# A change to a kernel

A Trainium2 kernel in raw Bass. Each change is traced through the code before it is run; then its result is given, and at the end why.

## The inputs

From the reference program:

~~~python
kernel_name = 'mk_flamingo_gated_d2_seqx_r4_8abd23'
~~~

The reference program's inputs, by name, type and shape:

~~~text
x: float32 [4, 1024, 256]
ctx_1024: float32 [4, 77, 256]
mask_BxS2_bk0: bool [4, 77]
g_xattn: float32 [2]
g_ffn: float32 [2]
L0_xattn_Wq: float32 [256, 256]
L0_xattn_bq: float32 [256]
L0_xattn_Wk: float32 [256, 256]
L0_xattn_bk: float32 [256]
L0_xattn_Wv: float32 [256, 256]
L0_xattn_bv: float32 [256]
L0_xattn_Wo: float32 [256, 256]
L0_xattn_bo: float32 [256]
L0_ffn_router_weight: float32 [8, 256]
L0_ffn_gate_up_proj: float32 [8, 256, 256]
L0_ffn_down_proj: float32 [8, 256, 128]
L0_ffn_shared_gate_w: float32 [512, 256]
L0_ffn_shared_up_w: float32 [512, 256]
L0_ffn_shared_down_w: float32 [256, 512]
L0_ffn_shared_expert_gate_w: float32 [1, 256]
L1_xattn_W_Q: float32 [256, 1024]
L1_xattn_W_K: float32 [256, 1024]
L1_xattn_W_V: float32 [256, 1024]
L1_xattn_W_O: float32 [1024, 256]
L1_ffn_gate_w: float32 [32, 256]
L1_ffn_w_gate_up: float32 [32, 256, 256]
L1_ffn_w_down: float32 [32, 128, 256]
L1_ffn_shared_w_gate_up: float32 [256, 256]
L1_ffn_shared_w_down: float32 [128, 256]
~~~

## The kernel

This version passes the check below. Parts that the changes do not touch are left out, as marked.

~~~python
from contextlib import ExitStack
import numpy as np
import concourse.bass as bass
from concourse import mybir
ALU = mybir.AluOpType
ACT = mybir.ActivationFunctionType
AX = mybir.AxisListType
F32 = mybir.dt.float32
BF16 = mybir.dt.bfloat16
I32 = mybir.dt.int32
F32R = mybir.dt.float32r
P = 128
B, L, D = 4, 1024, 256
S = 77
T = B * L
TILES = T // P
CHUNK = 512
CT = CHUNK // P
CHUNKS = T // CHUNK
KD = D // P
# ... lines 21 to 31 left out
HS = H1 * S
EPS = 1e-5
E1, K1, CAP = 32, 4, 256
SLOTS = E1 * CAP
CHOSEN = 16384
SLOT0 = CHOSEN + CAP
ROW = 292
# ... lines 39 to 44 left out
def want(eng, sem, value):
    if isinstance(value, int) and value <= 0:
        return
    eng.wait_ge(sem, value)
# ... lines 49 to 54 left out
class Chain:
# ... lines 56 to 72 left out
    def need(self, count):
        wait_apart(self.eng, self.sem, count, self.passed)
    def __call__(self, ins):
        self.need(self.mark(ins))
def build(nc, io):
    root = ExitStack()
    with root:
# ... lines 80 to 83 left out
        bank = root.enter_context(nc.psum_tensor("bank", [P, 8, 512], F32))
        x = sb("x_res", [P, TILES, D])
        ident = sb("ident", [P, P])
# ... lines 87 to 164 left out
        def normalise_job(dve, c):
# ... lines 166 to 168 left out
            rows = rows_of(c).rearrange("p (t k) w -> p t k w", k=K0)
            for t in range(CT):
                src = x[:, c * CT + t, :].rearrange("p (a n) -> p a n", a=1).broadcast_to([P, K0, D])
                dve.tensor_scalar(rows[:, t, :, 0:D], src, mv[:, c % 2, t, 0:1], rstd[:, c % 2, t:t + 1],
                                  ALU.subtract, ALU.mult).then_inc(ln_xn, 1)
        def transposes_job(pe, c):
# ... lines 175 to 177 left out
            for t in range(CT):
                for k in range(KD):
                    last = pe.transpose(bank[:, k, t * P:(t + 1) * P], rows_of(c)[:, K0 * t, k * P:(k + 1) * P], ident[:])
            last.then_inc(ln_T, 1)
        def ln_transpose_job(pe, q, par):
            pe.wait_ge(ln_xn, 4 * q + 4)
            want(pe, ln_xT, 2 * q)
            for t in range(CT):
                for k in range(KD):
                    last = pe.transpose(bank[:, k, t * P:(t + 1) * P], xn[:, par, t, k * P:(k + 1) * P], ident[:])
# ... lines 188 to 193 left out
        with one:
# ... lines 195 to 250 left out
            with nc.Block() as block:
# ... lines 252 to 327 left out
                def _(pool):
                    pool.memset(ident[:], 0.0).then_inc(ident_zero, 1)
# ... lines 330 to 333 left out
                    pool.affine_select(out=ident[:], in_=ident[:], compare_op=ALU.not_equal, fill=1.0, base=0,
# ... lines 335 to 351 left out
                def _(act):
# ... lines 353 to 361 left out
                    def scores(c):
# ... lines 363 to 391 left out
                    for c in range(CHUNKS):
                        scores(c)
# ... lines 394 to 465 left out
                def _(pe):
# ... lines 467 to 500 left out
                    def scores(c):
# ... lines 502 to 515 left out
                    def fold_heads(m):
# ... lines 517 to 520 left out
                        for i in range(KD):
# ... lines 522 to 524 left out
                            for hh, rows in enumerate(heads):
                                pe.matmul(bank[:, FOLD[i][hh], 0:BS], wqT1[rows, m % NH, i * P:(i + 1) * P], kT1[rows, m % 2, :],
                                          start=True, stop=True).then_inc(f1_mm, 1)
                        for i in range(B // 2):
                            want(pe, f1_out, 8 * m + 2 * i + 2)
                            for b in range(2):
                                at = slice((2 * i + b) * S, (2 * i + b + 1) * S)
                                for hh, rows in enumerate(heads):
                                    half = pe.matmul(bank[0:S, FOLD[i][hh], b * D:(b + 1) * D], vT1[rows, m % 2, at],
                                                     wo1[rows, m % NH, :], start=True, stop=True)
# ... lines 535 to 544 left out
                    def correlation():
# ... lines 546 to 551 left out
                        for c in range(8):
                            last = pe.transpose(bank[0:B, c // 4, (c % 4) * P:(c % 4 + 1) * P], sumU[:, c, :], ident[:])
# ... lines 554 to 556 left out
                    for c in range(CHUNKS):
                        if c + 1 < CHUNKS:
                            ln_transpose_job(pe, c + 1, (c + 1) % 2)
                        scores(c)
# ... lines 561 to 582 left out
        def load_scores(sp, b, to):
            for low, src in enumerate((wqk_hi_d, wqk_lo_d)):
                sp.dma_start(to[:, low * KD * HS:(low + 1) * KD * HS].bitcast(F32).rearrange("p (k n) -> p k n", k=KD),
                             src[b].rearrange("(k p) n -> p k n", p=P)).then_inc(wqk_in, 16)
        two = ExitStack()
        with two:
# ... lines 589 to 606 left out
            outrow0 = sb("outrow0", [P, TILES * K0], I32, at=two)
# ... lines 608 to 618 left out
            selb = sb("selb", [P, TILES, E0], BF16, at=two)
            cum0 = sb("cum0", [P, TILES + 1, E0], BF16, at=two)
# ... lines 621 to 705 left out
            def parts(q, wqk, vwo, at):
# ... lines 707 to 712 left out
                if j < 5:
                    rows = slice((j - 3) * CHUNK, (j - 2) * CHUNK)
                    return [(vwo[b, rows, :].rearrange("(j p) n -> p j n", p=P), at.rearrange("p (j n) -> p j n", n=D))]
# ... lines 716 to 719 left out
            with nc.Block() as block:
                @block.sync
                def _(sp):
# ... lines 723 to 766 left out
                    for e in range(E0):
                        first = sp.value_load(clrtab[0:1, e:e + 1], min_val=0, max_val=PAD0 - 2 * P)
                        clear_rows0(bass.ds(first, 2 * P))
# ... lines 770 to 792 left out
                def _(pool):
# ... lines 794 to 810 left out
                    pool.iota(outrow0[:], pattern=[[K0 * P, TILES], [1, K0]], base=0, channel_multiplier=K0).then_inc(consts0, 1)
# ... lines 812 to 824 left out
                    def dispatch(c, j):
# ... lines 826 to 839 left out
                    for c in range(-1, CHUNKS - 2):
# ... lines 841 to 845 left out
                        if c >= 0:
                            dispatch(c, 0)
                            dispatch(c, 1)
                        low_part(c + 1, 0)
                        if c >= 0:
                            dispatch(c, 2)
                        low_part(c + 1, 1)
                        if c >= 0:
                            dispatch(c, 3)
# ... lines 855 to 857 left out
                    for j in range(CT):
                        dispatch(c, j)
                    for j in range(CT):
                        dispatch(c + 1, j)
# ... lines 862 to 872 left out
                def _(act):
# ... lines 874 to 909 left out
                    def normalise(a):
# ... lines 911 to 914 left out
                        rows = rows_of(a).rearrange("p (t k) w -> p t k w", k=K0)
                        for t in range(CT):
                            src = x[:, a * CT + t, :].rearrange("p (a n) -> p a n", a=1).broadcast_to([P, K0, D])
                            act.activation(rows[:, t, :, 0:D], src, ACT.Identity, scale=rstd[:, par, t:t + 1],
# ... lines 919 to 995 left out
                def _(dve):
# ... lines 997 to 1007 left out
                    def route(c):
# ... lines 1009 to 1024 left out
                        step.need(chosen)
# ... lines 1026 to 1033 left out
                        step.need(chosen_too)
# ... lines 1035 to 1044 left out
                    def weigh(c):
# ... lines 1046 to 1050 left out
                        step.need(both)
# ... lines 1052 to 1058 left out
                        step.need(slots)
                        dve.tensor_copy(place0[:, c % 3, :], slotk0[:])
                        rows = rows_of(c)
                        dve.tensor_copy(rows[:, :, D:D + 1].bitcast(I32),
# ... lines 1063 to 1065 left out
                        dve.tensor_reduce(rows[:, :, D + 1:D + 2].rearrange("p r a -> p (r a)"),
# ... lines 1067 to 1120 left out
                    def block_table():
# ... lines 1122 to 1126 left out
                        step.need(began)
# ... lines 1128 to 1220 left out
                def _(pe):
                    def product3(to, a_hi, a_lo, b_hi, b_lo, start, stop):
                        pe.matmul(to, a_hi, b_hi, start=start, stop=False)
                        pe.matmul(to, a_hi, b_lo, start=False, stop=False)
                        return pe.matmul(to, a_lo, b_hi, start=False, stop=stop)
# ... lines 1226 to 1240 left out
                    def ranks(c):
                        pe.wait_ge(rank_ready, RANK + c + 1)
                        tiles = slice(c * CT, (c + 1) * CT)
                        to = bank[:, 1, 0:CT * E0]
                        pe.matmul(to, tri0[:], selb[:, tiles, :].rearrange("p t e -> p (t e)"), start=True, stop=False)
                        pe.matmul(to, allone0[:], cum0[:, tiles, :].rearrange("p t e -> p (t e)"), start=False, stop=True)\
                          .then_inc(rank_mm, 1)
                        if c == CHUNKS - 1:
                            pe.matmul(bank[:, 1, CT * E0:CT * E0 + E0], allone0[:], cum0[:, TILES, :], start=True, stop=True)\
                              .then_inc(rank_mm, 1)
                    def gate_up(c, u, half):
                        g = SU * c + u
                        free, done, to = ((sg_ready, gate_mm, 4), (prod_ready, up_mm, 6))[half]
                        want(pe, free, g - 1)
                        cols = slice((2 * u + half) * P, (2 * u + half + 1) * P)
                        for k in range(KD):
                            last = product3(bank[:, to + u % 2, :], shared_hi[:, k, cols], shared_lo[:, k, cols],
# ... lines 1258 to 1316 left out
                    def block_rows(s):
                        pe.wait_ge(in_x[s % NX], XIN[s % NX] + 16 * (s // NX + 1))
                        want(pe, ln_xT, XT + s - 1 if s > 1 else 0)
                        for b in range(2):
                            for k in range(KD):
                                last = pe.transpose(bank[:, s % 2, (k * 2 + b) * P:(k * 2 + b + 1) * P],
                                                    x_rows(s)[:, b, k * P:(k + 1) * P], ident[:])
# ... lines 1324 to 1336 left out
                    def block_hidden(s):
                        pe.wait_ge(prod_ready, U0 + s + 1)
                        pe.wait_ge(lo_ready, U0 + s - 1)
                        for b in range(2):
                            last = pe.transpose(bank[:, 6 + s % 2, b * P:(b + 1) * P], prod0[:, s % 2, b * P:(b + 1) * P], ident[:])
# ... lines 1342 to 1372 left out
        xbT = sb("xbT", [P, KD, T], at=late)
        JC = -(-HS // P)
        JL = HS - (JC - 1) * P
# ... lines 1376 to 1389 left out
        def shared_up_job(pe, c):
# ... lines 1391 to 1393 left out
            for half in range(2):
                for k in range(KD):
                    last = pe.matmul(bank[:, at + half, :], sgu[:, k, half * P:(half + 1) * P],
                                     xbT[:, k, c * CHUNK:(c + 1) * CHUNK], start=k == 0, stop=k == KD - 1)
# ... lines 1398 to 1422 left out
        with three:
            SPLIT = [(0, 6), (6, 6), (12, 4)]
            HP = SPLIT[2][0]
            values0 = sb("even_values", [P, 2 * JC * D], F32R, at=three)
            values1 = sb("odd_values", [P, 2 * JC * D], F32R, at=three)
# ... lines 1428 to 1430 left out
            def vwo_part(b, low):
                return (values0, values1)[b % 2][:, low * JC * D:(low + 1) * JC * D]
            wr1 = sb("wr1", [P, KD, E1], at=three)
            tri = sb("tri", [P, P], BF16, at=three)
            allone = sb("allone", [P, P], BF16, at=three)
            ones1 = sb("ones1", [P, E1], at=three)
            full = sb("full", [P, E1], at=three)
            outrow = sb("outrow", [P, TILES], I32, at=three)
            y0 = xbT[:, KD - 1, T - CT * K0 * D:].rearrange("p (n k d) -> p n k d", n=CT, k=K0)
            ln = {}
            for s in "ab":
                ln[s] = dict(bst=sb(f"bst_{s}", [P, 2, 6], at=three), mv=sb(f"mv_{s}", [P, 2, 2], at=three),
                             veps=sb(f"veps_{s}", [P, 2, 1], at=three), rstd=sb(f"rstd_{s}", [P, 2, 1], at=three),
                             summed=sem(f"{s}_summed"), stats=sem(f"{s}_stats"), eps=sem(f"{s}_eps"),
# ... lines 1445 to 1449 left out
            rows = sb("rows", [P, 3, ROW], at=three)
            att = sb("att", [P, 2, HS], at=three)
            attT_hi = sb("attT_hi", [P, JC * P], F32R, at=three)
            attT_lo = sb("attT_lo", [P, JC * P], F32R, at=three)
# ... lines 1454 to 1457 left out
            tk = sb("tk", [P, 2, E1], at=three)
            ew = sb("ew", [P, 2, E1], at=three)
            mselb = sb("mselb", [P, 2, E1], BF16, at=three)
            cum = sb("cum", [P, 2, E1], BF16, at=three)
            ws1 = sb("ws1", [P, 2, 2], at=three)
            wn = sb("wn", [P, 2, E1], at=three)
            far = sb("far", [P, 2, E1], at=three)
            slot = sb("slot", [P, 2, E1], at=three)
            place = sb("place", [P, 3, 8], I32, at=three)
            logits1 = bank[:, 7, 256:256 + E1]
            w3_in, vwo_in = sem("w3_in"), sem("vwo_in")
# ... lines 1469 to 1471 left out
            a_xn, a_T, a_xT = sem("a_xn"), sem("a_T"), sem("a_xT")
            e_mm, mx_ready, exp_done, att_ready = sem("e_mm"), sem("mx_ready"), sem("exp_done"), sem("att_ready")
            at_T, at_out, av_mm, av_added = sem("at_T"), sem("at_out"), sem("av_mm"), sem("av_added")
            b_xn, b_T, b_xT = sem("b_xn"), sem("b_T"), sem("b_xT")
            r_mm, top_ready, ngm_ready, ew_ready, msel_ready = (sem("r_mm"), sem("top_ready"), sem("ngm_ready"),
                                                            sem("ew_ready"), sem("msel_ready"))
            pos_mm, pos_read, place_ready = sem("pos_mm"), sem("pos_read"), sem("place_ready")
# ... lines 1479 to 1484 left out
            def steps_pipelined(first, step_fn):
                first()
                for n in range(TILES + 3):
                    step_fn(n, n % 2, n < TILES, 1 <= n <= TILES, 2 <= n < TILES + 2, 3 <= n)
# ... lines 1489 to 1492 left out
        with four:
# ... lines 1494 to 1504 left out
            other = sb("other_sum", [P, TILES, D], at=four)
            other_in, other_base = first_in, [at + 16 for at in first_base]
            def rows_part(sums, q, chunks=1):
                return sums[0:T, :].rearrange("(c p j) d -> p c (j d)", p=P, j=CT)[:, q:q + chunks, :]
# ... lines 1509 to 1529 left out
            def experts_pipelined(step_fn):
# ... lines 1531 to 1535 left out
                for s in range(3, E1 + 2):
                    step_fn(s, s % NB, s < E1, s <= E1, True)
            with nc.Block() as block:
                @block.sync
                def _(sp):
# ... lines 1541 to 1543 left out
                    def load_values(b):
                        for low, src in enumerate((vwo_hi_d, vwo_lo_d)):
                            w = vwo_part(b, low)
                            sp.dma_start(w[:, 0:(JC - 1) * D].bitcast(F32).rearrange("p (j n) -> p j n", n=D),
                                         src[b, 0:(JC - 1) * P, :].rearrange("(j p) n -> p j n", p=P)).then_inc(vwo_in, 16)
                            sp.dma_start(w[0:JL, (JC - 1) * D:].bitcast(F32), src[b, (JC - 1) * P:HS, :]).then_inc(vwo_in, 16)
# ... lines 1550 to 1556 left out
                    sp.dma_start(wr1[:], io["wr1"].rearrange("(k p) n -> p k n", p=P)).then_inc(w3_in, 16)
                    sp.dma_start(sgu[:], io["sgu1"].rearrange("(k p) n -> p k n", p=P)).then_inc(w3_in, 16)
                    sp.dma_start(sdn[:], io["sd1"]).then_inc(w3_in, 16)
                    for n in range(TILES):
# ... lines 1561 to 1564 left out
                        if n % 8 == 4 and b < B:
                            want(sp, av_mm, 8 * (b - 1))
                            load_values(b)
                        if n == TILES - NB:
                            for e in range(NB):
                                load_expert(e, in4[e])
                        if n > TILES - NB:
                            for e in AHEAD[3 * (n - TILES + NB - 1):3 * (n - TILES + NB)]:
                                load_expert(e, ahead_in)
                        sp.wait_ge(av_added, n + 1)
# ... lines 1575 to 1579 left out
                    for i in range(3):
                        sp.wait_ge(sent[i], 16 * K1 * len(range(i, TILES, 3)))
                    for e in range(NB):
                        load_rows(e)
                    for e in range(NB, E1):
# ... lines 1585 to 1590 left out
                    sp.wait_ge(added4[0], 16 * BLK * (E1 // 2))
# ... lines 1592 to 1594 left out
                def _(pool):
# ... lines 1596 to 1603 left out
                    def rstd(s, n, par):
                        r = ln[s]
                        pool.wait_ge(r["stats"], n + 1)
# ... lines 1607 to 1614 left out
                    def first():
                        pool.memset(xa[:, :, D - 1:D], 1.0).then_inc(c3, 1)
                        rstd("a", 0, 0)
                        pool.memset(tri[:], 1.0).then_inc(c3_zero, 1)
                        pool.memset(allone[:], 1.0).then_inc(c3, 1)
                        pool.iota(cum[:, 0, :], pattern=[[CAP // P, E1]], base=CAP // P, channel_multiplier=0,
                                  allow_small_or_imprecise_dtypes=True).then_inc(c3, 1)
                        pool.memset(rows[:], 0.0).then_inc(c3, 1)
                        pool.iota(outrow[:], pattern=[[P, TILES]], base=0, channel_multiplier=1).then_inc(c3, 1)
                        pool.memset(ones1[:], 1.0).then_inc(c3, 1)
                        pool.iota(full[:], pattern=[[CAP, E1]], base=SLOT0 + CAP, channel_multiplier=0,
                                  allow_small_or_imprecise_dtypes=True).then_inc(c3, 1)
                        pool.wait_ge(c3_zero, 1)
                        pool.affine_select(out=tri[:], in_=tri[:], compare_op=ALU.is_ge, fill=0.0, base=0,
                                           pattern=[[1, P]], channel_multiplier=-1).then_inc(c3_zero, 1)
                        pool.wait_ge(c3_zero, 2)
                        pool.affine_select(out=tri[:], in_=tri[:], compare_op=ALU.not_equal, fill=float(CHOSEN), base=0,
                                           pattern=[[1, P]], channel_multiplier=-1).then_inc(c3, 1)
                    def step(n, par, scores, values, routes, dispatch):
                        if scores and n + 1 < TILES:
                            rstd("a", n + 1, 1 - par)
                        if routes:
# ... lines 1637 to 1643 left out
                        if dispatch:
                            pool.wait_ge(place_ready, n - 2)
                            for k in range(K1):
                                pool.indirect_dma_start(
                                    slots_d, bass.IndirectOffsetOnAxis(ap=place[:, n % 3, k:k + 1], axis=0),
                                    rows[:, n % 3, :], None, bounds_check=SLOT0 + SLOTS - 1, oob_is_err=False)\
                                    .then_inc(sent[n % 3], 16)
                    steps_pipelined(first, step)
                    pool.iota(spare[:], pattern=[[P, BLK]], base=T, channel_multiplier=1).then_inc(spare_ready, 1)
                    pool.wait_ge(out_stored, 16 * TILES)
                    for e in range(E1):
# ... lines 1655 to 1662 left out
                    pool.wait_ge(added4[1], 16 * BLK * (E1 // 2))
                    for q in range(CHUNKS):
                        pool.wait_ge(summed, q + 1)
                        pool.dma_start(rows_part(out, q), places(x, q), accum_op=ALU.add).then_inc(merged, 16)
                    pool.wait_ge(merged, 16 * CHUNKS)
                @block.scalar
                def _(act):
                    def evict_a(n, par):
                        act.wait_ge(a_T, n + 1)
                        want(act, e_mm, 3 * (n - 1))
                        act.activation(xa_hi[:, par, :], bank[:, 6, D:2 * D], ACT.Copy).then_inc(a_hi, 1)
                    def norm_a(n, par):
                        act.wait_ge(ln["a"]["ready"], n + 1)
                        want(act, a_T, n - 1)
                        act.activation(xa[:, par, 0:D - 1], x[:, n, 0:D - 1], ACT.Identity, scale=ln["a"]["rstd"][:, par, :],
                                       bias=shift[:, par, :]).then_inc(a_xn, 1)
                    def first():
                        norm_a(0, 0)
                        evict_a(0, 0)
                    def evict_att(n, g):
                        act.wait_ge(at_T, 3 * n + (g + 1))
                        want(act, av_mm, n)
                        if g < 2:
                            act.activation(attT_hi[:, 4 * g * P:4 * (g + 1) * P], bank[:, 3 + g, :], ACT.Copy).then_inc(at_hi, 1)
                        else:
                            act.activation(attT_hi[:, 8 * P:9 * P], bank[:, 3, 0:P], ACT.Copy)
                            act.activation(attT_hi[0:JL, 9 * P:10 * P], bank[0:JL, 3, P:2 * P], ACT.Copy).then_inc(at_hi, 1)
                    def exps(n, par, a):
                        h0, count = SPLIT[a]
                        act.wait_ge(mx_ready, 3 * n + a + 1)
                        if a == 0:
                            want(act, last_ready, n - 1)
                        for i in range(count):
                            h = h0 + i
                            last = act.activation(att[:, par, h * S:(h + 1) * S], bank[:, a, i * S:(i + 1) * S], ACT.Exp,
                                                  scale=-1.0, bias=mx[:, par, h:h + 1], accum_out=den[:, par, 0, h:h + 1])
                        last.then_inc(exp_done, 1)
                    def step(n, par, scores, values, routes, dispatch):
                        if scores and n + 1 < TILES:
                            norm_a(n + 1, 1 - par)
                        if values:
                            evict_att(n - 1, 0)
                        if scores:
                            exps(n, par, 0)
                        if values:
                            evict_att(n - 1, 1)
                        if routes:
                            act.wait_ge(b_T, n - 1)
                            act.activation(xbT[:, :, (n - 2) * P:(n - 1) * P], bank[:, 5, D:2 * D].rearrange("p (k t) -> p k t", k=KD),
                                           ACT.Copy).then_inc(b_xT, 1)
                        if values:
                            evict_att(n - 1, 2)
                        if scores and n + 1 < TILES:
                            evict_a(n + 1, 1 - par)
                        if scores:
                            exps(n, par, 1)
                        if routes:
                            act.wait_ge(top_ready, n - 1)
                            act.activation(ngm[:, par, :], t8[:, par, 0:1], ACT.Copy, scale=-1.0).then_inc(ngm_ready, 1)
                        if scores:
                            exps(n, par, 2)
                        if routes:
                            act.wait_ge(ngm_ready, n - 1)
                            act.wait_ge(msel_ready, n - 1)
                            act.activation(ew[:, par, :], logits1, ACT.Exp, bias=ngm[:, par, :]).then_inc(ew_ready, 1)
                    steps_pipelined(first, step)
                    for c in range(EARLY_SHARED):
                        shared_silu_job(act, c)
                    def step(s, j, transposed, hidden, output):
                        if hidden:
                            act.wait_ge(g_mm, s)
                            want(act, g_hid, s - 2)
                            act.activation(sgE[:, (j + 1) % 2, :], bank[:, 2 + (j + 1) % 2, 0:CAP], ACT.Silu)\
                               .then_inc(g_silu, 1)
                        if transposed:
                            act.wait_ge(g_T, s + 1)
                            want(act, g_mm, s - 1)
                            act.activation(xgT[:, j % 2, :, :].rearrange("p k t -> p (k t)"), bank[:, j % 2, :],
                                           ACT.Copy).then_inc(g_xT, 1)
                        if shared_at(s, 0) is not None:
                            shared_silu_job(act, shared_at(s, 0))
                    experts_pipelined(step)
                    for c in range(BEHIND_SHARED, CHUNKS):
                        shared_silu_job(act, c)
                @block.vector
                def _(dve):
                    chain = Chain(dve, d3, passed)
                    def experts_added(n):
                        if n < CT:
                            dve.wait_ge(first_in[n], first_base[n] + 16)
                            for k in range(K0):
                                chain(dve.tensor_tensor(tile(n), tile(n), y0[:, n, k, :], ALU.add))
                        elif n % CT == 0:
                            c = n // CT
                            dve.wait_ge(chunk_in[c], chunk_base[c] + 32)
                    def sums(s, n, par):
                        dve.bn_stats(ln[s]["bst"][:, par, :], tile(n)).then_inc(ln[s]["summed"], 1)
                    def stats(s, n, par):
                        dve.wait_ge(ln[s]["summed"], n + 1)
                        dve.bn_aggr(ln[s]["mv"][:, par, :], ln[s]["bst"][:, par, :]).then_inc(ln[s]["stats"], 1)
                    def largest(n, par, a):
                        h, count = SPLIT[a]
                        dve.wait_ge(e_mm, 3 * n + a + 1)
                        want(dve, exp_done, 3 * n - 5 + a)
                        e = bank[:, a, 0:count * S].rearrange("p (h s) -> p h s", s=S)
                        dve.tensor_reduce(mx[:, par, h:h + count], e, AX.X, ALU.min).then_inc(mx_ready, 1)
                    def low_a(n, par):
                        dve.wait_ge(a_hi, n + 1)
                        want(dve, e_mm, 3 * (n - 1))
                        dve.tensor_tensor(xa_lo[:, par, :], bank[:, 6, D:2 * D], xa_hi[:, par, :].bitcast(F32), ALU.subtract)\
                           .then_inc(a_xT, 1)
                    def low_att(n, g):
                        dve.wait_ge(at_hi, 3 * n + (g + 1))
                        want(dve, av_mm, n)
                        for j, w, p1 in ((4 * g, 4, P),) if g < 2 else ((8, 1, P), (9, 1, JL)):
                            cols = slice(j * P, (j + w) * P)
                            at = (j - 4 * g) % 4 * P
                            last = dve.tensor_tensor(attT_lo[0:p1, cols], bank[0:p1, 3 + g % 2, at:at + w * P],
                                                     attT_hi[0:p1, cols].bitcast(F32), ALU.subtract)
                        last.then_inc(at_out, 1)
                    def inverse(n, par, h0, h1, groups):
                        dve.wait_ge(exp_done, 3 * n + groups)
                        return chain.mark(dve.reciprocal(den[:, par, 1, h0:h1], den[:, par, 0, h0:h1]))
                    def scale_heads(par, h0, h1):
                        heads = att[:, par, h0 * S:h1 * S].rearrange("p (h s) -> p h s", s=S)
                        over = den[:, par, 1, h0:h1].rearrange("p (h a) -> p h a", a=1).broadcast_to([P, h1 - h0, S])
                        return dve.tensor_tensor(heads, heads, over, ALU.mult)
                    def norm_b(n, par):
                        want(dve, sent[n % 3], 16 * K1 * (n // 3))
                        dve.tensor_copy(rows[:, n % 3, D:D + 1].bitcast(I32), outrow[:, n:n + 1])
                        dve.wait_ge(ln["b"]["ready"], n + 1)
                        want(dve, b_T, n - 1)
                        dve.tensor_scalar(rows[:, n % 3, 0:D], tile(n), ln["b"]["mv"][:, par, 0:1], ln["b"]["rstd"][:, par, :],
                                          ALU.subtract, ALU.mult).then_inc(b_xn, 1)
                    def first():
                        experts_added(0)
                        sums("a", 0, 0)
                        stats("a", 0, 0)
                        experts_added(1)
                        sums("a", 1, 1)
                        stats("a", 1, 1)
                        dve.wait_ge(c3, 8)
                        low_a(0, 0)
                    def step(n, par, scores, values, routes, dispatch):
                        m, mp, r = n - 3, 1 - par, n - 2
                        ahead = scores and n + 1 < TILES
                        later = scores and n + 2 < TILES
                        added = 2 <= n < TILES + 2
# ... lines 1811 to 1837 stand in the diff
                            largest(n, par, 1)
                        if later:
                            experts_added(n + 2)
                            dve.wait_ge(a_xn, n + 1)
                            sums("a", n + 2, par)
                        if scores:
                            largest(n, par, 2)
                        if later:
                            stats("a", n + 2, par)
                        if values:
                            low_att(n - 1, 1)
# ... lines 1849 to 1854 stand in the diff
                            dve.wait_ge(top_ready, r + 1)
                            chain(dve.memset(t8[:, par, K1:8], SENTINEL))
                            took = chain.mark(dve.match_replace(tk[:, par, :], t8[:, par, :], logits1, NEG))
                            chain.need(took)
# ... lines 1859 to 1868 stand in the diff
                            scale_heads(par, HP, H1).then_inc(last_ready, 1)
                        if routes:
                            dve.wait_ge(ew_ready, r + 1)
                            weight = chain.mark(dve.scalar_tensor_tensor(wn[:, par, :], tk[:, par, :], NEG, ew[:, par, :],
                                                                         ALU.is_equal, ALU.mult, accum_out=ws1[:, par, 0:1]))
                            chain.need(weight)
                            weight = chain.mark(dve.reciprocal(ws1[:, par, 1:2], ws1[:, par, 0:1]))
                            chain.need(weight)
                            chain.mark(dve.scalar_tensor_tensor(rows[:, r % 3, D + 1:D + 1 + E1], wn[:, par, :], ws1[:, par, 1:2],
                                                                tg[:, 3:4].broadcast_to([P, E1]), ALU.mult, ALU.mult))
                    steps_pipelined(first, step)
                    for c in range(EARLY_SHARED):
                        shared_hidden_job(dve, c)
                    dve.wait_ge(out_stored, 16 * TILES)
                    for c in range(EARLY_SHARED):
                        shared_out_job(dve, c)
                    def step(s, j, transposed, hidden, output):
                        if hidden:
                            dve.wait_ge(g_silu, s)
                            want(dve, g_down, s - 2)
                            dve.tensor_tensor(hidT[:, (j + 1) % 2, :], sgE[:, (j + 1) % 2, :],
                                              bank[:, 2 + (j + 1) % 2, CAP:2 * CAP], ALU.mult).then_inc(g_hid, 1)
                        if output:
                            m = (j - 2) % NY
                            dve.wait_ge(g_down, s - 1)
                            for b in range(BLK):
                                last = dve.tensor_scalar(y[:, m, b, :], bank[:, 4 + j % 2, b * D:(b + 1) * D],
                                                         xg[:, (j - 2) % NB, b, D + s - 1:D + s], None, ALU.mult)
                            last.then_inc(g_y, 1)
                        if transposed:
                            dve.wait_ge(in4[j], expert_arrived(s))
                            want(dve, added4[j % 2], 16 * BLK * ((s - NY) // 2 + 1))
                            dve.tensor_tensor(target[:, j % NY, :], xg[:, j, :, D:D + 1].bitcast(I32)
                                              .rearrange("p b a -> p (b a)"), spare[:], ALU.min).then_inc(targets, 1)
                        if shared_at(s, 0) is not None:
                            shared_hidden_job(dve, shared_at(s, 0))
                        if shared_at(s, 1) is not None:
                            shared_out_job(dve, shared_at(s, 1))
                    dve.wait_ge(spare_ready, 1)
                    experts_pipelined(step)
                    for c in range(BEHIND_SHARED, CHUNKS + 1):
                        if c < CHUNKS:
                            shared_hidden_job(dve, c)
                        if c > BEHIND_SHARED:
                            shared_out_job(dve, c - 1)
                    for q in range(CHUNKS):
                        dve.wait_ge(other_in[q // 2], other_base[q // 2] + 16)
                        dve.wait_ge(sh_out, SH + q + 1)
                        dve.tensor_tensor(x[:, q * CT:(q + 1) * CT, :], x[:, q * CT:(q + 1) * CT, :], other[:, q * CT:(q + 1) * CT, :], ALU.add)\
                           .then_inc(summed, 1)
                @block.tensor
                def _(pe):
                    def product3(to, a_hi, a_lo, b_hi, b_lo, start, stop):
                        pe.matmul(to, a_hi, b_hi, start=start, stop=False)
                        pe.matmul(to, a_hi, b_lo, start=False, stop=False)
                        return pe.matmul(to, a_lo, b_hi, start=False, stop=stop)
                    def transpose_a(n, par):
                        pe.wait_ge(a_xn, n + 1)
                        want(pe, a_xT, n)
                        for k in range(KD):
                            last = pe.transpose(bank[:, 6, (KD + k) * P:(KD + k + 1) * P], xa[:, par, k * P:(k + 1) * P],
                                                ident[:])
                        last.then_inc(a_T, 1)
                    def first():
                        transpose_a(0, 0)
                        pe.wait_ge(c3, 8)
                    def score(n, par, a):
                        if a == 0:
                            pe.wait_ge(wqk_in, 32 * (n // 8 + 1))
                            pe.wait_ge(a_xT, n + 1)
                        want(pe, exp_done, 3 * n + a - 2)
                        h, count = SPLIT[a]
                        cols = slice(h * S, (h + count) * S)
                        to = bank[:, a, 0:count * S]
                        for k in range(KD):
                            tok = slice(k * P, (k + 1) * P)
                            last = product3(to, xa_hi[:, par, tok], xa_lo[:, par, tok], wqk_part(n // 8, 0)[:, k, cols],
                                            wqk_part(n // 8, 1)[:, k, cols], k == 0, k == KD - 1)
                        last.then_inc(e_mm, 1)
                    def transpose_att(n, par, g):
                        if g == 0:
                            pe.wait_ge(att_ready, n + 1)
                        if g == 1:
                            pe.wait_ge(last_ready, n + 1)
                        want(pe, at_out, 3 * n + (g - 1 if g != 1 else -1))
                        for j in range(4 * g, min(4 * g + 4, JC)):
                            w = min(P, HS - j * P)
# ... lines 1956 to 1981 stand in the diff
                            if scores:
                                score(n, par, a)
                            if values and a < 2:
                                transpose_att(n - 1, 1 - par, a)
                        if routes:
                            pe.wait_ge(b_xn, r + 1)
                            pe.wait_ge(av_added, r + 1)
                            for k in range(KD):
                                last = pe.transpose(bank[:, 5, D + k * P:D + (k + 1) * P], rows[:, r % 3, k * P:(k + 1) * P], ident[:])
# ... lines 1991 to 2007 stand in the diff
                    for c in range(EARLY_SHARED):
                        shared_down_job(pe, c)
                    def step(s, j, transposed, hidden, output):
                        if transposed:
                            pe.wait_ge(in4[j], expert_arrived(s))
                            if s == NB:
                                pe.wait_ge(ahead_in, AHEAD0 + 32 * NA)
                            want(pe, g_xT, s - 1)
                            for b in range(BLK):
                                for k in range(KD):
                                    last = pe.transpose(bank[:, j % 2, k * CAP + b * P:k * CAP + (b + 1) * P],
                                                        xg[:, j, b, k * P:(k + 1) * P], ident[:])
                            last.then_inc(g_T, 1)
                        if hidden:
                            q, gate_up = (j + 1) % 2, expert_weights_of(s - 1)[0]
                            pe.wait_ge(g_xT, s)
                            if s == 1:
                                pe.wait_ge(sh_out, SH + EARLY_SHARED - 1)
                            want(pe, g_hid, s - 2)
                            for half in range(2):
                                for k in range(KD):
                                    last = pe.matmul(bank[:, 2 + q, half * CAP:(half + 1) * CAP],
                                                     gate_up[:, k, half * P:(half + 1) * P], xgT[:, q, k, :],
                                                     start=k == 0, stop=k == KD - 1)
                            last.then_inc(g_mm, 1)
                        if output:
                            q, down = j % 2, expert_weights_of(s - 2)[1]
                            pe.wait_ge(g_hid, s - 1)
                            if s == 2:
                                pe.wait_ge(sh_out, SH + EARLY_SHARED)
                            want(pe, g_y, s - 3)
                            for b in range(BLK):
                                last = pe.matmul(bank[:, 4 + q, b * D:(b + 1) * D], hidT[:, q, b * P:(b + 1) * P],
                                                 down, start=True, stop=True)
                            last.then_inc(g_down, 1)
                        if shared_at(s, 0) is not None:
                            shared_up_job(pe, shared_at(s, 0))
                        if shared_at(s, 1) is not None:
                            shared_down_job(pe, shared_at(s, 1))
                    experts_pipelined(step)
                    for c in range(BEHIND_SHARED, CHUNKS + 1):
                        if c < CHUNKS:
# ... lines 2050 to 2060 left out
def kernel(**inputs):
# ... lines 2062 to 2068 left out
    arrays = {
# ... lines 2070 to 2084 left out
        "wr1": a["L1_ffn_gate_w"].T,
# ... lines 2086 to 2096 left out
~~~

## The check

Each version is built for the chip and then run in the instruction-level simulator with its race detector on. The run must end, and the outputs must be finite and agree with the reference within bounds. A version can fail by a data race, a semaphore race, a deadlock, NaN or inf, wrong values, a read of memory that it has not written, or a refusal by the build. The simulator fills memory that was never written with NaN and refuses most reads of bytes that still belong to an earlier tile.

## Change 1, to the kernel above

~~~diff
--- before.py
+++ after.py
@@ -1811,27 +1811,25 @@
                         if added:
                             dve.wait_ge(av_mm, n - 1)
                             dve.tensor_tensor(tile(n - 2), tile(n - 2), bank[:, 5, 0:D], ALU.add).then_inc(av_added, 1)
+                        if added:
+                            dve.wait_ge(av_added, n - 1)
+                            sums("b", n - 2, par)
+                            stats("b", n - 2, par)
+                        if scores:
+                            largest(n, par, 0)
                         if dispatch:
                             dve.wait_ge(pos_mm, m + 1)
                             pos = bank[:, 6, 0:E1]
                             picked = chain.mark(dve.tensor_tensor(far[:, mp, :], pos, full[:], ALU.is_ge))
-                        if added:
-                            dve.wait_ge(av_added, n - 1)
-                            sums("b", n - 2, par)
+                        if routes:
+                            norm_b(r, par)
                         if dispatch:
                             chain.need(picked)
                             dve.scalar_tensor_tensor(slot[:, mp, :], far[:, mp, :], FAR, pos, ALU.mult, ALU.add)\
                                .then_inc(pos_read, 1)
-                        if added:
-                            stats("b", n - 2, par)
-                        if dispatch:
                             dve.wait_ge(pos_read, m + 1)
                             want(dve, sent[m % 3], 16 * K1 * (m // 3))
                             dve.max(place[:, m % 3, :], slot[:, mp, :]).then_inc(place_ready, 1)
-                        if scores:
-                            largest(n, par, 0)
-                        if routes:
-                            norm_b(r, par)
                         if values:
                             low_att(n - 1, 0)
                         if scores:
@@ -1849,6 +1847,10 @@
                             low_att(n - 1, 2)
                         if ahead:
                             low_a(n + 1, 1 - par)
+                        if scores:
+                            inv = inverse(n, par, 0, HP, 2)
+                            chain.need(inv)
+                            scale_heads(par, 0, HP).then_inc(att_ready, 1)
                         if routes:
                             dve.wait_ge(r_mm, r + 1)
                             dve.max(t8[:, par, :], logits1).then_inc(top_ready, 1)
@@ -1859,10 +1861,6 @@
                             dve.scalar_tensor_tensor(mselb[:, par, :], tk[:, par, :], NEG, ones1[:], ALU.is_equal, ALU.mult)
                             dve.scalar_tensor_tensor(cum[:, 1 - par, :], tk[:, par, :], NEG, cum[:, par, :],
                                                      ALU.is_equal, ALU.add).then_inc(msel_ready, 1)
-                        if scores:
-                            inv = inverse(n, par, 0, HP, 2)
-                            chain.need(inv)
-                            scale_heads(par, 0, HP).then_inc(att_ready, 1)
                         if scores:
                             inv = inverse(n, par, HP, H1, 3)
                             chain.need(inv)
@@ -1956,26 +1954,38 @@
                             last = pe.transpose(bank[0:w, 3 + g % 2, (j % 4) * P:(j % 4 + 1) * P],
                                                 att[:, par, j * P:j * P + w], ident[:])
                         last.then_inc(at_T, 1)
-                    def values_mm(n, par):
-                        pe.wait_ge(vwo_in, 64 * (n // 8 + 1))
-                        want(pe, av_added, n)
-                        for j in range(JC):
+                    ROUTER_AT = 3
+                    def router(r):
+                        pe.wait_ge(b_xT, r + 1)
+                        want(pe, ew_ready, r)
+                        if r == 0:
+                            pe.wait_ge(w3_in, 48)
+                        for k in range(KD):
+                            last = pe.matmul(bank[:, 7, 256:256 + E1], xbT[:, k, r * P:(r + 1) * P], wr1[:, k, :],
+                                             start=k == 0, stop=k == KD - 1)
+                        last.then_inc(r_mm, 1)
+                    def values_mm(n, first, end):
+                        if first == 0:
+                            pe.wait_ge(vwo_in, 64 * (n // 8 + 1))
+                            want(pe, av_added, n)
+                        for j in range(first, end):
                             if j % 4 == 0:
                                 pe.wait_ge(at_out, 3 * n + (j // 4 + 1))
                             w = min(P, HS - j * P)
                             hi, lo = (vwo_part(n // 8, low)[0:w, j * D:(j + 1) * D] for low in range(2))
                             last = product3(bank[:, 5, 0:D], attT_hi[0:w, j * P:(j + 1) * P], attT_lo[0:w, j * P:(j + 1) * P],
                                             hi, lo, j == 0, j == JC - 1)
-                        last.then_inc(av_mm, 1)
+                        if end == JC:
+                            last.then_inc(av_mm, 1)
                     def step(n, par, scores, values, routes, dispatch):
                         m, mp, r = n - 3, 1 - par, n - 2
-                        if dispatch:
-                            pe.wait_ge(msel_ready, m + 1)
-                            pe.wait_ge(a_xT, min(n + 1, TILES))
-                            to = bank[:, 6, 0:E1]
-                            pe.matmul(to, tri[:], mselb[:, mp, :], start=True, stop=False)
-                            pe.matmul(to, allone[:], cum[:, mp, :], start=False, stop=True).then_inc(pos_mm, 1)
                         for a in range(3):
+                            if a == 1 and dispatch:
+                                pe.wait_ge(msel_ready, m + 1)
+                                pe.wait_ge(a_xT, min(n + 1, TILES))
+                                to = bank[:, 6, 0:E1]
+                                pe.matmul(to, tri[:], mselb[:, mp, :], start=True, stop=False)
+                                pe.matmul(to, allone[:], cum[:, mp, :], start=False, stop=True).then_inc(pos_mm, 1)
                             if a == 2 and scores and n + 1 < TILES:
                                 want(pe, pos_read, m + 1)
                                 transpose_a(n + 1, 1 - par)
@@ -1991,17 +2001,12 @@
                             last.then_inc(b_T, 1)
                         if values:
                             transpose_att(n - 1, 1 - par, 2)
+                        if values:
+                            values_mm(n - 1, 0, ROUTER_AT)
                         if routes:
-                            pe.wait_ge(b_xT, r + 1)
-                            want(pe, ew_ready, r)
-                            if r == 0:
-                                pe.wait_ge(w3_in, 48)
-                            for k in range(KD):
-                                last = pe.matmul(bank[:, 7, 256:256 + E1], xbT[:, k, r * P:(r + 1) * P], wr1[:, k, :],
-                                                 start=k == 0, stop=k == KD - 1)
-                            last.then_inc(r_mm, 1)
+                            router(r)
                         if values:
-                            values_mm(n - 1, 1 - par)
+                            values_mm(n - 1, ROUTER_AT, JC)
                     steps_pipelined(first, step)
                     for c in range(EARLY_SHARED):
                         shared_up_job(pe, c)
~~~

### Trace

1. Hunks in order.
   - DVE step, first hunk: `sums("b")`/`stats("b")`, `largest(n, par, 0)` and `norm_b(r, par)` move up around the `far`/`slot`/`place` chain. Touches banks 0, 5 and 6, `rows`, `place`, `pos_mm`, `pos_read`, `place_ready`, `e_mm`.
   - DVE, second and third hunks: the `inverse`/`scale_heads(par, 0, HP)` block moves from after `msel_ready` to before the wait on `r_mm`. Touches `den`, `att`, `exp_done`, `att_ready`.
   - PE, fourth hunk: new `router(r)` (bank 7, columns 256 to 287, `xbT`, `wr1`); `values_mm` is split by `first`/`end` (bank 5, columns 0 to 255). The pos matmuls (bank 6, columns 0 to 31) go from the step's head to `a == 1`.
   - PE, fifth hunk: `values_mm(n - 1, 0, 3)`, then `router(r)`, then `values_mm(n - 1, 3, 10)`. Before, the router with its wait on `b_xT` came first.

2. DVE order: can `largest(n, par, 0)` in front of the `pos_mm` wait deadlock? It waits `e_mm >= 3n+1`, from `score(n, par, 0)`. On PE that score now precedes the pos matmuls; it needs `a_xT >= n+1` (`low_a(n)`, DVE step n-1) and `exp_done >= 3n-2` (`exps(n-1, 0)`). At n=3: `e_mm >= 10`, `a_xT >= 4`, `exp_done >= 7`, none produced by a later DVE instruction of step 3. At n=34 (TILES=32) `scores` is false and only the dispatch part runs, with m=31. No cycle.

3. Does `norm_b(r)` ahead of `place` harm `rows` or Pool's DMA? At n=3, r=1 writes `rows[:, 1]` and m=0 dispatches `rows[:, 0]`, so the slots differ. At n=5, r=3 reuses slot 0 behind `sent[0] >= 64`, issued by Pool in step 3. `ln["b"]["ready"]` depends on stats that now come earlier. The weights written late in step n-1 carry a chain mark, and `chain.need(picked)` waits for a later count on that semaphore before `place_ready`. For columns 0 to D-1, DVE's earlier wait on `r_mm` follows `b_T`, hence `b_xn`. Closed.

4. Does the earlier `inverse(n, par, 0, HP, 2)` wait on something behind it? It needs `exp_done >= 3n+2`, `exps(n, 1)`. On ACT this stands before `act.wait_ge(top_ready, n - 1)`, so it needs no `top_ready` from the DVE block now below. Among its inputs, `mx_ready 3n+2`, `b_T n-1` and `a_T n+2` come from `largest(n, par, 1)`, `norm_b` and PE's `a == 2` part, all earlier. The chain marks are counted in the new program order. Closed.

5. Pos matmuls at `a == 1`: bank 6 at n=3 is protected by `pe.wait_ge(a_xT, min(n + 1, TILES))`, value 4, so ACT's and DVE's reads of the transposed half are done. `transpose_a(4)` follows behind `want(pe, pos_read, m + 1)`, value 1. `msel_ready >= 1` comes from DVE step 2. `cum[:, mp]` is overwritten in step 3 only after DVE has waited on `pos_mm`. At n=34 the wait is on 32, which is reached. Closed; these waits also show two halves of one bank being kept apart deliberately.

6. Accumulation split: can `start=True` of the router clear the open sum in bank 5? The Trainium skill's PSUM page says that `first_mm` clears the bits of the output's own 2 KiB bank only. The router writes bank 7; the open group is in bank 5. Trip j=0 has start, j=9 has stop, and `end == JC` gives one `av_mm`. The `at_out` waits at j=0, 4, 8 remain (3(n-1)+1, +2, +3). The numbers survive the interleave. `logits1` is protected by `want(pe, ew_ready, r)`, with ACT reading after `msel_ready`.

7. Bank 5 has a second tenant. PE writes `bank[:, 5, D + k * P:...]` with the transposes of `rows` and raises `b_T`. ACT then runs `act.activation(xbT[...], bank[:, 5, D:2 * D]..., ACT.Copy).then_inc(b_xT, 1)`. Question: what keeps that read apart from `values_mm`, which writes `bank[:, 5, 0:D]`, the same bank on all four quadrants?
   - Before: `pe.wait_ge(b_xT, r + 1)` in the router preceded every matmul of `values_mm` on PE's queue, so ACT had finished.
   - After, n=2 (r=0): PE raises `b_T`=1, runs `transpose_att(1, 1, 2)`, then starts `values_mm(1, 0, 3)`. Its waits are `vwo_in >= 64`, `av_added >= 1` and `at_out >= 4`. `b_xT >= 1` is waited only in `router(0)`, after nine matmuls.

8. Could one of those waits imply `b_xT` anyway? `at_out >= 4` comes from `low_att(1, 0)`, which waits `at_hi >= 4`, from `evict_att(1, 0)`. On ACT that stands before `exps(2, 0)`, `evict_att(1, 1)` and the `b_xT` copy. `transpose_att(1, 1, 2)` also wants only `at_out >= 4`. `av_added >= 1` comes from the start of DVE step 2. `vwo_in` is loaded by SP. None is downstream of the copy. A middle trip, n=17 (r=15): `at_out >= 49`, `av_added >= 16`, while `b_xT >= 16` is again waited later. Last trip with both, n=32: the same shape. The read and the nine writes are unordered.

9. Disjoint columns do not help: the Trainium skill's PSUM page states that a TensorE write with a ScalarE read of one bank and quadrant at once raises `PSUM_COLLISION`, and that protection must go by bank and quadrant. ACT is released by `b_T`, just when PE has only two short transposes left before its first write, so an overlap is likely as well as permitted.

10. Weighing: no cycle, no unwritten read and no damaged sum was found. The fault is the lost order between ACT's copy from bank 5 and the first part of `values_mm`, on every step from n=2 to n=32. The forecast is a PSUM bank conflict reported as a data race; the only doubt is whether the detector treats different columns of one bank as a conflict.

Verdict before the run: it fails with a data race (chance of passing: 10 in 100).

### Result

The version failed with a data race.

~~~text
PsumBankConflict: PSUM bank conflict (core 0): Activation READ(bank) and the earlier PE WRITE(bank) both use PSUM bank 5, partitions 0-31, and nothing orders them: the earlier instruction is PE instruction #2464 and engine Activation is only synchronized with PE instructions through #2453.
Prior Instruction I-14128 :  PE Matmult out=[dt.float32@bank_set+2560:[[4096, 128], [1, 256]]] in=[dt.float32r@even_values_set+512:[[5120, 128], [1, 256]], dt.float32r@attT_lo_set+256:[[1280, 128], [1, 128]]] start_tensor_calc=False stop_tensor_calc=False tile_size=(128, 128) tile_position=(0, 0) 
Current Instruction I-9970 : ACT Activation wait:S[b_T]>=1 out=[dt.float32@xbT_set:[[8192, 128], [4096, 2], [1, 128]]] in=[dt.float32@bank_set+2816:[[4096, 128], [1, 256]], 0, 1, 0] func=ActivationFunctionType.Copy  update:S[b_xT]++1
~~~

## Trying a fix

Steps 7 to 9 found this fault. The message shows it at n=2: PE #2464 writes `bank`+2560 from `attT_lo`+256, the ninth product (j=2) of `values_mm(1, 0, 3)`. ACT reads `bank`+2816, also bank 5, with only `b_T` behind it.

~~~diff
--- before.py
+++ after.py
@@ -2003,4 +2003,6 @@
                             transpose_att(n - 1, 1 - par, 2)
                         if values:
+                            if routes:
+                                pe.wait_ge(b_xT, r + 1)
                             values_mm(n - 1, 0, ROUTER_AT)
                         if routes:
~~~

From n=2 to n=32 PE now waits for ACT's copy before its first write to columns 0 to 255 of bank 5; n=1 has no copy. The copy needs `b_T` and earlier `at_T` counts, all raised before this wait, so no cycle arises. The router stays between the two parts, and its own wait still serves n=33. The moved DVE blocks and pos matmuls recount cleanly; left-out lines are the remaining risk. Chance of passing: 91 in 100.

The patched version passed the check.

The run confirms that one PE wait on `b_xT` orders ACT's copy before the first part of `values_mm`; the patched version was not run on a chip. This cures the fault. It gives up the overlap of that copy with the first nine matmuls, but the split, the router's place and its late wait on `ew_ready` stay, as do the moved DVE blocks and pos matmuls, which no run tested alone. No other printed place shows the slip. The list of what the copy needs was too short: on ACT it also stands behind `exps(n, par, 0)`, which waits for DVE's `mx_ready` and `last_ready`. Those counts need nothing that PE issues after the new wait, so there is still no cycle.

## Why change 1 failed

The deciding rule is the one on the Trainium skill's PSUM page: protection goes by bank and quadrant, not by column. Before the change, the router's `pe.wait_ge(b_xT, r + 1)` stood ahead of all of `values_mm` and protected the copy. By that page a TensorE write that overlaps a ScalarE read mostly gives wrong reads, so on a chip ACT's copy could put wrong data into `xbT` (not run).

The trace in hindsight. Steps 7 and 8 decided it, and both hold: the wait on `b_xT` had moved behind nine matmuls into bank 5, and none of the waits left in front of them lies behind ACT's copy.

Step 10's doubt, whether different columns of one bank count as a conflict, is settled: the message reports `READ(bank)` and `WRITE(bank)` on disjoint columns. Step 3's ordering of the weights by `chain.need(picked)` rests partly on `Chain` lines left out. The trace named no second fault; the patched version keeps all the other moves and passes.

To carry over. When a PE wait is moved behind part of the matmuls it used to precede, check each bank those matmuls write for another engine's read or write in the same quadrants that only that wait ordered, even at other columns of the bank.
